# A change to a kernel

A Trainium2 kernel in raw Bass. Each change is traced through the code before it is run; then its result is given, and at the end why.

## The inputs

From the reference program:

~~~python
kernel_name = 'mk_gnn_preln_d4_gnn_r8_0139c0'
~~~

The reference program's inputs, by name, type and shape:

~~~text
x: float32 [12500, 64]
src: int32 [212500]
dst: int32 [212500]
edge_attr_16: float32 [212500, 16]
edge_attr_64: float32 [212500, 64]
L0_gnn_We_w: float32 [64, 64]
L0_gnn_We_b: float32 [64]
L0_gnn_eps: float32 [1, 1]
L0_gnn_W1: float32 [64, 128]
L0_gnn_b1: float32 [128]
L0_gnn_W2: float32 [128, 64]
L0_gnn_b2: float32 [64]
L1_gnn_W_m1: float32 [144, 64]
L1_gnn_b_m1: float32 [64]
L1_gnn_W_m2: float32 [64, 64]
L1_gnn_b_m2: float32 [64]
L1_gnn_W_u1: float32 [128, 64]
L1_gnn_b_u1: float32 [64]
L1_gnn_W_u2: float32 [64, 64]
L1_gnn_b_u2: float32 [64]
L1_gnn_gamma: float32 [64]
L1_gnn_beta: float32 [64]
L2_gnn_theta_w: float32 [64, 64]
L2_gnn_theta_b: float32 [64]
L2_gnn_phi_w: float32 [64, 64]
L2_gnn_phi_b: float32 [64]
L3_gnn_ws0: float32 [64, 128]
L3_gnn_wn0: float32 [64, 128]
L3_gnn_b0: float32 [128]
L3_gnn_ws1: float32 [128, 128]
L3_gnn_wn1: float32 [128, 128]
L3_gnn_b1: float32 [128]
L3_gnn_ws2: float32 [128, 64]
L3_gnn_wn2: float32 [128, 64]
L3_gnn_b2: float32 [64]
~~~

## The kernel

This version passes the check below. Parts that the changes do not touch are left out, as marked.

~~~python
import numpy as np
import concourse.bass as bass
from concourse import mybir
from contextlib import ExitStack
N = 12500
E = 212500
D = 64
H = 128
P = 128
LN_EPS = 1e-5
U = 16
HALF = U // 2
NT = -(-E // (P * U)) * U
NIT = NT // U
FULL = 100
QUADS = FULL // 4 - 1
ROW_TILES = 2 * QUADS
TAIL = -(-E // P) - FULL * U - ROW_TILES
ROW_AT = 0
GATHERS = FULL * U + TAIL
LATE = QUADS * 4 * U
QROWS = P // 2
assert 0 < TAIL < U
CHUNKS = -(-N // P)
ROWS = CHUNKS * P
COLS = ROWS + P
C7 = 7
NLOOP = CHUNKS // C7
NC = C7 * P
NF = C7 * D
# ... lines 31 to 52 left out
def gnn(nc, x_in, src_in, dst_in, next_in, dstrow_in, prevrow_in, ea_in, ef_in, pack_in, out):
    ctx = ExitStack()
    with ctx:
        def sb(name, shape, dt=F32):
            return ctx.enter_context(nc.sbuf_tensor(name, shape, dt))
        def sem(name):
            return ctx.enter_context(nc.semaphore(name))
        widths = [D, D, D, D, H, D]
        table = [nc.dram_tensor(f"table{k}", (ROWS, w), F32).ap() for k, w in enumerate(widths)]
        table_nm = [t.rearrange("(p c) f -> p (c f)", p=P) for t in table]
# ... lines 63 to 71 left out
        x_nm = sb("x_nm", [P, CHUNKS * D])
        h_nm = sb("h_nm", [P, CHUNKS * D])
        src_idx = sb("src_idx", [P, NT + U], I32)
# ... lines 75 to 100 left out
        def bank(b, n=512, o=0, rows=P):
            return PS[0:rows, b * 512 + o:b * 512 + o + n]
        def n3(ap):
            return ap.rearrange("p (c f) -> p c f", c=C7)
        msg_f, rest, S_f = arena[:, 0:U * H], arena[:, U * D:AR - U * P], arena[:, AR - U * P:AR]
        S = S_f.rearrange("p (t w) -> p t w", t=U)
        gathered = [sem(f"gathered{j}") for j in range(U)]
        phase = sem("phase")
        phases = dict(sp=0, act=0, pool=0, dve=0, pe=0)
        def hold(eng):
            eng.nop(nofuse=True)
        def arrive(eng, who):
            phases[who] += 1
            eng.drain().then_inc(phase, 1)
        def barrier(eng, who):
            arrive(eng, who)
            eng.wait_ge(phase, 5 * phases[who])
# ... lines 118 to 120 left out
        class Pass:
            def __init__(self, k, name, rows):
                self.k, self.rows, self.width = k, rows, widths[k]
                self.msg = (msg_f[:, 0:U * self.width]).rearrange("p (t f) -> p t f", t=U)
                self.idx_ready = [sem(f"{name}_idx_ready{h}") for h in range(2)]
                self.s_ready = sem(f"{name}_s_ready")
                self.first = ROW_TILES if k > 2 else 0
                self.summed = sem(f"{name}_summed")
                self.used = self.summed
                self.added = sem(f"{name}_added")
        PL0, PL1, PL2, PL3a, PL3b, PL3c = (Pass(k, n, r) for k, (n, r) in enumerate(
            [("l0", P), ("l1", D + 1), ("l2", D), ("l3a", D), ("l3b", H), ("l3c", D)]))
# ... lines 133 to 135 left out
        for ps, n in ((PL3a, "l3a"), (PL3b, "l3b"), (PL3c, "l3c")):
# ... lines 137 to 139 left out
        PL1.used = sem("l1_used")
        PL2.used = sem("l2_used")
        def acc_slot(T, rows):
            return bank((2, 3, 6, 7)[T % 4], P, 0, rows)
        def late_slot(t, rows):
            return bank(6 + t // 4 % 2, P, t % 4 * P, rows)
        def late_slots(who, stages, eng, body, tiles, more):
            for stage in stages:
                stage.start(eng, who)
            at = LATE
            for k in range(NLOOP + more):
                if k < NLOOP:
                    tiles(at, slot_at(k))
                    at = slot_at(k)
                body(k)
        def turn_of(k, late):
            return k - late if 0 <= k - late < NLOOP else None
        row_f = arena[:, U * H:AR - U * P]
        row_msg = row_f[:, 0:2 * H].rearrange("p (h f) -> p h f", h=2)
        row_S = row_f[:, 2 * H:2 * H + 2 * P].rearrange("p (h w) -> p h w", h=2)
        row_at = {who: row_f[0:1, 4 * P + k * P:5 * P + k * P].bitcast(I32).rearrange("p (h r) -> p h r", h=2)
                  for k, who in enumerate(("sp", "act"))}
        rows_of = {"sp": range(0, QROWS), "act": range(QROWS, P)}
        row_engine = {"sp": mybir.EngineType.SP, "act": mybir.EngineType.Activation}
        row_idx_in = {who: [sem(f"{who}_row_idx_in{h}") for h in range(2)] for who in ("sp", "act")}
        def row_numbers_in(eng, who, n, h):
            r = rows_of[who]
            eng.dma_start(row_at[who][:, h, :], row_idx[bass.ds(n, 1), r[0]:r[-1] + 1]
                          ).then_inc(row_idx_in[who][h], 16)
        def row_loads(eng, ps, who, h, quarter):
            at = slice(quarter * 16, quarter * 16 + 16)
            _, rows = nc.values_load_multi_w_load_instructions(
                row_at[who][:, h, at], engines=[row_engine[who]], min_val=0, max_val=ROWS - 1,
                skip_runtime_bounds_check_because="src holds node numbers below N, turned into rows of the table")
            for p, r in zip(rows_of[who][at], rows):
                eng.dma_start(row_msg[p:p + 1, h, 0:ps.width], table[ps.k][bass.ds(r, 1), :]
                              ).then_inc(ps.rows_landed[h], 16)
        def row_turn(eng, ps, who, q, h, between=None):
            eng.wait_ge(rows_summed[h], q + ps.turns + 1)
            eng.wait_ge(row_idx_in[who][h], q * 16 + (ps.k - 3) * (QUADS + 1) * 16 + 16)
            hold(eng)
            for quarter in range(4):
                row_loads(eng, ps, who, h, quarter)
                if quarter == 3:
                    row_numbers_in(eng, who, q * 2 + h + 2, h)
                if between:
                    between(quarter)
        def row_numbers_done(eng, ps, who):
            for h in range(2):
                eng.wait_ge(row_idx_in[who][h], (ps.k - 2) * (QUADS + 1) * 16)
        def pool_gathers_rows(pool, ps):
            def four(i, g, js):
                pool.wait_ge(ps.used, i * U + 4 * g + 4)
                if g % 2 == 0:
                    pool.wait_ge(ps.idx_ready[g // 2], i * 16 + 16)
                hold(pool)
                for j in js:
                    pool.indirect_dma_start(
# ... lines 198 to 208 stand in the diff
                for g in range(4):
                    pool.wait_ge(used, i * n + (g + 1) * q)
                    if g % 2 == 0:
                        pool.wait_ge(ps.idx_ready[g // 2], i * 16 + 16)
                    hold(pool)
                    for j in range(4 * g, 4 * g + 4):
                        pool.indirect_dma_start(
                            out=ps.msg[:, j, :], out_offset=None, in_=table[ps.k],
                            in_offset=bass.IndirectOffsetOnAxis(ap=idxw[:, j:j + 1], axis=0)
                        ).then_inc(gathered[j], 16)
        def idx_in(sp, ps, i, half):
            sp.dma_start(idxw[:, half * HALF:(half + 1) * HALF], src_idx[:, bass.ds(i * U + ps.first + half * HALF, HALF)]
                         ).then_inc(ps.idx_ready[half], 16)
# ... lines 222 to 224 left out
        def next_idx_summed(sp, ps, i, half):
            sp.wait_ge(ps.summed, i * U + half * HALF + HALF + U)
            hold(sp)
            idx_in(sp, ps, i + 1, half)
        def tile_landed(eng, ps, i, j):
            eng.wait_ge(gathered[j], i * 16 + (landed_before[ps.k][j] + 1) * 16)
# ... lines 231 to 233 left out
        def dve_bases(columns):
            _, b = nc.values_load_multi_w_load_instructions(
# ... lines 236 to 239 left out
        def dve_s(dve, ps, i, column, js, numbers=None):
# ... lines 241 to 245 left out
        def dve_add(dve, ps, b, i, js, first=0):
            for j in js:
                dve.wait_ge(ps.summed, i * U + j + 1 + U)
# ... lines 249 to 271 left out
        out_stored = sem("out_stored")
# ... lines 273 to 295 left out
        class Stage:
            def __init__(self, name, on=None, turns=NLOOP, **steps):
                self.steps = {who: names.split() for who, names in steps.items()}
                on = on or {}
                self.sem = {who: on[who].sem[who] if who in on else sem(f"{name}_{who}") for who in steps}
                self.base = {who: on[who].end[who] if who in on else 0 for who in steps}
                self.end = {who: self.base[who] + (turns + 1) * len(names) for who, names in self.steps.items()}
                self.told = {who: 0 for who in steps}
            def start(self, eng, who):
                if who in self.sem:
                    eng.sem_inc(self.sem[who], len(self.steps[who]))
            def done(self, ins, who, name):
                names = self.steps[who]
                assert names[self.told[who] % len(names)] == name, (who, name)
                self.told[who] += 1
                ins.then_inc(self.sem[who], 1)
            def after(self, eng, i, *whos):
                for what in whos:
                    who, name = what.rstrip("<").split(".")
                    k = len(self.steps[who])
                    ahead = 0 if what.endswith("<") else k
                    eng.wait_ge(self.sem[who], i * k + self.base[who] + ahead + self.steps[who].index(name) + 1)
        def skewed(eng, who, stages, body, count=NLOOP):
# ... lines 319 to 327 left out
            barrier(eng, who)
        NORM = "{0}sum {0}centred {0}sumsq {0}var {0}rstd {0}normed"
        AX0 = Stage("ax0", turns=NLOOP // 2, dve=NORM.format("") + " tab", act="squared std")
        AX1 = Stage("ax1", turns=NLOOP // 2, dve=NORM.format("") + " tab", act="squared std", sp="stored")
        AY = Stage("ay", turns=NLOOP // 2, pe="HT0 HT1", act="hT0 hT1")
        B0 = Stage("b0", pe="Z", act="zT", pool="zero xb", on=dict(pe=AY, act=AX0))
        B1 = Stage("b1", pe="O", dve="x", on=dict(dve=AX0))
        BY = Stage("by", act="squared std", dve=NORM.format(""), pool="even odd", on=dict(act=AX1, dve=AX1))
        BT = Stage("bt", pe="HT TAB", act="hT hT2 tab", sp="stored", on=dict(act=AY))
        C0 = Stage("c0", pe="H1T RU", act="hc hc2 agT h1T h1T2 rT rT2", pool="zero hb", on=dict(pe=B0, act=B0, pool=B0))
        C1 = Stage("c1", pe="O", act="vsquared vstd", dve="v0 v " + NORM.format("v"), pool="scaled shifted x",
                   on=dict(pe=B1, act=BY, dve=B1, pool=BY))
        CY = Stage("cy", act="squared std", dve="sum centred sumsq var rstd normed2 normed", on=dict(act=BT, dve=BY))
        CT = Stage("ct", pe="HT THPH", act="hT hT2", on=dict(pe=BT))
        CU = Stage("cu", act="tab", dve="diff", sp="stored")
        D0 = Stage("d0", act="aggc", pool="zero", on=dict(act=C0, pool=C0))
        D1 = Stage("d1", pe="T", dve="y keep kept", pool="clear x", on=dict(pe=C0, dve=C1, pool=C1))
# ... lines 345 to 356 stand in the diff
        tb2_f = arena[:, AR - NC:AR]
        tb2 = tb2_f.rearrange("p (h c f) -> p h c f", h=2, c=C7)
        hc, xc, sq, hs, tb, vv = (n3(a) for a in (hc_f, xc_f, sq_f, hs_f, tb_f, v_f))
# ... lines 360 to 368 stand in the diff
            return bass.ds(i * NC, NC)
        NA = C7 // 2 * P + P
        NB = NC - NA
        OA = NA // P * D
        (c_hc, c_uT, c_r, c_xc_f, c_sq_f, c_hs_f, c_hT, c_tb_f, c_v_f, c_vn_f, c_h1, c_xv_f, c_sv_f, c_hb_f, c_deg
         ) = carve(NF, NC, NA, NF, NF, NF, NA, NF, NF, NF, NA, NF, NF, NF, P)
        c_xc, c_sq, c_hs, c_tb, c_v, c_vn, c_xv, c_sv, c_hb = (
            n3(a) for a in (c_xc_f, c_sq_f, c_hs_f, c_tb_f, c_v_f, c_vn_f, c_xv_f, c_sv_f, c_hb_f))
        def half_of(c):
            return (0, c) if c < NA // P else (D, c - NA // P)
        in_pairs = (0, 4, 1, 5, 2, 6, 3)
        def halves():
            return [(0, 512), (512, NC)]
        def chunk(c, n=P):
            return slice(c * n, (c + 1) * n)
        s_tab = {lp: sem(f"rows_stored{n}") for n, lp in enumerate((AX1, BT, CU, DY, E2, F4))}
        block = ctx.enter_context(nc.Block())
        @block.sync
        def _(sp):
            sp.dma_start(W[:, :], pack_in).then_inc(s_load_x, 16)
            sp.dma_start(x_nm[:, :], x_in).then_inc(s_load_x, 16)
            sp.dma_start(src_idx[:, 0:NT], src_in).then_inc(s_load, 16)
            sp.dma_start(base[:, 0:NT], dst_in[0:1, :]).then_inc(s_load, 16)
            for k, a in enumerate((dst_in, next_in, dstrow_in, prevrow_in, dst_in[0:1, :].to_broadcast([P, NT]))):
                sp.dma_start(big[:, k * NT:(k + 1) * NT].bitcast(I32), a).then_inc(s_load, 16)
            barrier(sp, "sp")
            def store_loop(lp, what, src, dst, n, count=NLOOP):
                with sp.Fori(0, count) as i:
                    lp.after(sp, i, what)
                    sp.dma_start(dst[:, bass.ds(i * n, n)], src).then_inc(s_tab[lp], 16)
                    sp.wait_ge(s_tab[lp], i * 16 + 16)
                    sp.sem_inc(lp.sem["sp"], 1)
            for lp in s_tab:
                lp.start(sp, "sp")
            store_loop(AX1, "dve.tab", a_tb_f, table_nm[0], 2 * NF, NLOOP // 2)
            barrier(sp, "sp")
            def attributes_in(i, h):
                sp.wait_ge(PL0.summed, i * U + (h + 1) * HALF)
                sp.dma_start(ea_f[:, h * HALF * D:(h + 1) * HALF * D],
                             ea_in[bass.ds((i * 2 + h) * P, P), :]).then_inc(ea_in_sem[h], 16)
                sp.dma_start(ef[0:16, h, :], ef_in[:, bass.ds((i * 2 + h) * HALF * P, HALF * P)]
                             ).then_inc(ef_in_sem[h], 16)
            def terms_out(i, h):
                sp.wait_ge(ew_sb, i * 2 + h + 3)
                sp.dma_start(ew_dram[bass.ds((i * 2 + h) * P, P), :], ews[:, h, :]).then_inc(ew_stored, 16)
                sp.wait_ge(ew_stored, i * 32 + h * 16 + 16)
                sp.sem_inc(ew_free, 1)
# ... lines 416 to 439 left out
            def first_idx(ps):
                idx_in(sp, ps, 0, 0)
                idx_in(sp, ps, 0, 1)
            first_idx(PL1)
            with sp.Fori(0, NLOOP) as i:
                BT.after(sp, i, "act.tab")
                sp.dma_start(table_nm[1][:, nf(i)], tb2_f[:, 0:NF]).then_inc(s_tab[BT], 16)
                sp.dma_start(dst_rows[:, bass.ds(i * C7, C7), :], n3(tb2_f[:, NF:2 * NF])).then_inc(s_tab[BT], 16)
                sp.wait_ge(s_tab[BT], i * 32 + 32)
                sp.sem_inc(BT.sem["sp"], 1)
            barrier(sp, "sp")
            def windows_in(i, h):
# ... lines 452 to 456 left out
                _, b = nc.values_load_multi_w_load_instructions(
                    base[0:1, bass.ds(i * U + h * HALF, HALF)], engines=[mybir.EngineType.SP], min_val=0, max_val=N,
                    skip_runtime_bounds_check_because="dst holds node numbers below N, the padding N")
                for t in range(HALF):
                    sp.dma_start(win[:, h * HALF + t, :], dst_dram[bass.ds(b[t], P), :]).then_inc(win_in[h], 16)
            def sent_terms_in(i, h):
                sp.wait_ge(PL1.used, i * 4 + h * 2 + 2)
                sp.dma_start(ewl[:, h, :], ew_dram[bass.ds((i * 2 + h) * P, P), :]).then_inc(ew_in_sem[h], 16)
# ... lines 465 to 480 left out
            def mask_in(i, h):
                sp.wait_ge(scanned, i * 4 + h * 2 + 2)
                sp.dma_start(mask[:, h, :], mask_dram[0:1, bass.ds((i * 2 + h) * HALF * P, HALF * P)]
# ... lines 484 to 486 left out
            with sp.Fori(1, NIT) as i:
# ... lines 488 to 490 left out
            barrier(sp, "sp")
            first_idx(PL3a)
            store_loop(DY, "dve.normed", hs_f, table_nm[3], NF)
            barrier(sp, "sp")
            def idx_pass(ps):
                row_numbers_in(sp, "sp", 0, 0)
                row_numbers_in(sp, "sp", 1, 1)
                with sp.Fori(0, QUADS) as q:
                    for h in range(2):
# ... lines 500 to 540 stand in the diff
        def _(pool):
            pool.memset(src_idx[:, NT:NT + U], 0).then_inc(s_zero, 1)
            pool.memset(base[:, NT:NT + HALF], 0).then_inc(s_zero, 1)
            pool.memset(rel[:, NT:NT + HALF], 0.0).then_inc(s_zero, 1)
            pool.memset(rel_end[:, NT:NT + HALF], 0.0).then_inc(s_zero, 1)
            pool.wait_ge(s_zero, 4)
            pool.memset(agg[D:P, :], 0.0).then_inc(s_zero, 1)
            pool.memset(agg[0:D, ROWS:COLS], 0.0).then_inc(s_zero, 1)
            pool.wait_ge(s_zero, 6)
            barrier(pool, "pool")
            barrier(pool, "pool")
            pool_gathers(pool, PL0, PL0.used, 1)
            barrier(pool, "pool")
            def on_pool(stage, i, name, ins):
                stage.done(ins, "pool", name)
                stage.after(pool, i, "pool." + name)
            def spread_row(name):
                return w(name).rearrange("p (c f) -> p c f", c=1).to_broadcast([P, C7, D])
# ... lines 559 to 574 left out
            def loop_c(k, x, v, y, t, u):
# ... lines 576 to 579 left out
                if x:
# ... lines 581 to 583 left out
                    C0.done(pool.tensor_tensor(c_hb, n3(h_nm[:, nf(k)]), spread_row("bu2"), ALU.add), "pool", "hb")
                if v:
# ... lines 586 to 589 left out
                    on_pool(C1, n, "x", pool.tensor_tensor(x_nm[:, nf(n)], c_vn_f, x_nm[:, nf(n)], ALU.add))
            skewed(pool, "pool", (C0, C1, CY, CT, CU), loop_c)
            pool_gathers(pool, PL2, PL2.used, 1)
            barrier(pool, "pool")
            def loop_d(k, x, v, y, t):
                if v:
                    on_pool(D1, k - 1, "clear", pool.tensor_copy(kept, w("zero").to_broadcast([P, NF])))
                if x:
                    D0.after(pool, k, "act.aggc")
                    on_pool(D0, k, "zero", pool.tensor_copy(agg[0:D, ncol(k)], w("zero")[0:D].to_broadcast([D, NC])))
                if v:
                    D1.after(pool, k - 1, "dve.kept")
                    on_pool(D1, k - 1, "x", pool.tensor_tensor(x_nm[:, nf(k - 1)], kept, x_nm[:, nf(k - 1)], ALU.add))
            skewed(pool, "pool", (D0, D1, DY, DT), loop_d)
            pool_gathers_rows(pool, PL3a)
            arrive(pool, "pool")
            pool.wait_ge(s_tab[E2], 16 * NLOOP)
            pool_gathers_rows(pool, PL3b)
            arrive(pool, "pool")
            pool.wait_ge(s_tab[F4], 16 * NLOOP)
            pool_gathers_rows(pool, PL3c)
            barrier(pool, "pool")
        @block.scalar
        def _(act):
            def copy(lp, i, name, dst, src, *waits, func=ACT.Copy, **kw):
                lp.after(act, i, *waits)
                lp.done(act.activation(dst, src, func, **kw), "act", name)
            def norm_parts(lp, i, pre=""):
                copy(lp, i, pre + "squared", sq_f, xc_f, f"dve.{pre}centred", func=ACT.Square)
                copy(lp, i, pre + "std", stat[:, 3], stat[:, 2], f"dve.{pre}var", func=ACT.Sqrt)
            barrier(act, "act")
            def loop_a(k, x, y):
                if x:
                    for h, lp in enumerate((AX0, AX1)):
                        copy(lp, k, "squared", a_sq[:, h], a_xc[:, h], "dve.centred", func=ACT.Square)
                    copy(AX0, k, "std", stat[:, 3], stat[:, 2], "dve.var", func=ACT.Sqrt)
                    copy(AX1, k, "std", stat1[:, 3], stat1[:, 2], "dve.var", func=ACT.Sqrt)
                if y:
                    for h in range(2):
                        copy(AY, k - 1, f"hT{h}", agg[0:D, ncol((k - 1) * 2 + h)], bank(2 * h, NC, rows=D),
                             f"pe.HT{h}", scale=one_eps[0:D, :])
            AX0.start(act, "act")
            skewed(act, "act", (AX1, AY), loop_a, NLOOP // 2)
# ... lines 633 to 636 left out
            act.sem_inc(ew_sb, 2)
# ... lines 638 to 641 left out
            def split_copy(lp, i, name, dst, b, *waits, **kw):
                copy(lp, i, name, dst[:, 0:NB], bank(b, NB), *waits, **kw)
# ... lines 644 to 662 left out
            act.sem_inc(spread, 2)
            act.sem_inc(relued, 2)
# ... lines 665 to 674 left out
            def relu_sums(i, g):
                act.wait_ge(PL1.used, i * 4 + g + 5)
                act.wait_ge(PL1.summed, i * U + 4 * g + 4)
                act.activation(msg1[:, 4 * g:4 * g + 4, 0:D],
                               pre[:, g % 2, :].rearrange("p (t f) -> p t f", t=4), ACT.Relu).then_inc(relued, 1)
# ... lines 680 to 723 left out
            def back_copy(i, g):
                act.wait_ge(back_t, i * 4 + g + 3)
                act.wait_ge(PL2.summed, i * U + 4 * g + 12)
                act.activation(back[:, g % 2, :], bank(4 + g % 2, 4 * D), ACT.Copy).then_inc(back_sb, 1)
            act.sem_inc(back_sb, 2)
# ... lines 729 to 732 left out
            def loop_d(k, x, v, y, t):
# ... lines 734 to 736 left out
                if y:
                    copy(DY, m, "squared", sq_f, xc_f, "dve.centred", func=ACT.Square)
                if x:
                    if v:
                        D1.after(act, k - 1, "pe.T")
                    copy(D0, k, "aggc", aggc[0:D], agg[0:D, ncol(k)], func=ACT.Identity, bias=w("thb"))
                if y:
                    copy(DY, m, "std", stat[:, 3], stat[:, 2], "dve.var", func=ACT.Sqrt)
                if t:
                    copy(DT, r, "self", big[:, ncol(r)], bank(4, NC), "pe.SELF")
            def row_pass(ps):
                row_numbers_in(act, "act", 0, 0)
                row_numbers_in(act, "act", 1, 1)
                with act.Fori(0, QUADS) as q:
                    for h in range(2):
                        row_turn(act, ps, "act", q, h)
                row_numbers_done(act, ps, "act")
            def no_tiles(frm, to):
                pass
            skewed(act, "act", (D0, D1, DY, DT), loop_d)
# ... lines 757 to 784 stand in the diff
            barrier(act, "act")
            row_pass(PL3c)
            barrier(act, "act")
        @block.vector
        def _(dve):
            count = [0]
            def setup(ins):
                count[0] += 1
                ins.then_inc(s_setup, 1)
                dve.wait_ge(s_setup, count[0])
            def chain(lp, i, name, ins):
                lp.done(ins, "dve", name)
                lp.after(dve, i, "dve." + name)
            def norm_centre(lp, i, src, pre="", xc=xc, stat=stat):
                chain(lp, i, pre + "sum", dve.reduce_sum(stat[:, 0], src, AX.X))
                chain(lp, i, pre + "centred", dve.scalar_tensor_tensor(
                    out=xc, in0=stat[:, 0].to_broadcast([P, C7, D]), scalar=-1.0 / D, in1=src, op0=ALU.mult,
# ... lines 802 to 806 left out
            def norm_scale(lp, i, dst, pre="", relu=True, xc=xc, stat=stat):
# ... lines 808 to 810 left out
                if relu:
                    ins = dve.scalar_tensor_tensor(out=dst, in0=xc, scalar=0.0, in1=rstd.to_broadcast([P, C7, D]),
                                                   op0=ALU.max, op1=ALU.mult)
                else:
                    ins = dve.tensor_tensor(dst, xc, rstd.to_broadcast([P, C7, D]), ALU.mult)
# ... lines 816 to 834 left out
                    chain(lp, k, "tab", dve.tensor_tensor(a_tb[:, h], a_hs[:, h], bcast("we_b"), ALU.add))
            dve.wait_ge(s_load, 7 * 16)
            dst, nxt, dstrow, prevrow, base_b = (big[:, k * NT:(k + 1) * NT].bitcast(I32) for k in range(5))
# ... lines 838 to 847 left out
            def sum_pass(ps):
                dve.sem_inc(ps.added, 4)
# ... lines 850 to 857 left out
            def row_sums_pass(ps):
# ... lines 859 to 870 left out
                def row_add(q, h, done):
                    b = dve_bases(bass.ds(q * 2 + ROW_AT + h, 1))
                    dve.wait_ge(rows_summed[h], q + ps.turns + 2)
                    dve.wait_ge(ps.added, done + 4)
# ... lines 875 to 888 left out
                dve.sem_inc(ps.added, 4)
                if ps is PL3a:
                    dve.sem_inc(rows_added[0], 1)
                    dve.sem_inc(rows_added[1], 1)
# ... lines 893 to 900 left out
            def late_adds(ps):
                def tiles(frm, to):
                    for t in range(frm, to):
                        if t == frm or t % U == 0:
                            n = min(U - t % U, to - t)
                            b, t0 = dve_bases(slice(ps.first + t, ps.first + t + n)), t
                        dve.wait_ge(ps.summed, min(t // 4 * 4 + 4, GATHERS) + U)
                        dve.wait_ge(ps.added, t + 4)
                        win = agg[0:ps.rows, bass.ds(b[t - t0], P)]
                        dve.tensor_tensor(out=win, in0=late_slot(t, ps.rows), in1=win, op=ALU.add).then_inc(ps.added, 1)
                        if t + HALF < GATHERS:
                            dve_s(dve, ps, t // U, rel, [t % U + HALF], w("iota"))
                return tiles
# ... lines 914 to 957 left out
            dve.sem_inc(PL1.added, 4)
            dve.sem_inc(PL1.used, 4)
            def edge_sums(i, g):
# ... lines 961 to 969 left out
                dve.tensor_tensor(pre[:, g % 2, :], pre[:, g % 2, :],
                                  msg_f[:, 4 * g * D:4 * (g + 1) * D], ALU.add).then_inc(PL1.used, 1)
# ... lines 972 to 1023 left out
            dve.sem_inc(PL2.added, 4)
            dve.sem_inc(scanned, 4)
            def scan(i, g):
                dve.wait_ge(PL2.used, i * U + 4 * g + 4 + U)
# ... lines 1028 to 1037 left out
            def loop_d(k, x, v, y, t):
# ... lines 1039 to 1042 left out
                if v:
                    D1.after(dve, n, "pe.T")
                    chain(D1, n, "y", dve.tensor_tensor(v_f, bank(0, NF), h_nm[:, nf(n)], ALU.add))
                    chain(D1, n, "keep", dve.scalar_tensor_tensor(
                        out=hc, in0=vv, scalar=0.0, in1=no_in[:, bass.ds(n * C7, C7), :].to_broadcast([P, C7, D]),
                        op0=ALU.mult, op1=ALU.is_equal))
                if y:
                    norm_var(DY, m)
                if v:
                    D1.after(dve, n, "pool.clear")
                    hold(dve)
                    chain(D1, n, "kept", dve.copy_predicated(kept, hc_f.bitcast(I32), v_f))
                if y:
                    if t:
                        DT.after(dve, r, "pe.HT")
                    DY.after(dve, m, "sp.stored<")
                    norm_scale(DY, m, hs)
            skewed(dve, "dve", (D0, D1, DY, DT), loop_d)
            def mean_and_self(first, nextone, k):
                first.after(dve, k, "pe.M")
                chain(first, k, "mean", dve.tensor_tensor(
                    z_f.rearrange("p (c f) -> p c f", c=C7), bank(0, NC).rearrange("p (c f) -> p c f", c=C7),
                    rdeg[:, k * C7:(k + 1) * C7, :].to_broadcast([P, C7, H]), ALU.mult))
# ... lines 1066 to 1086 stand in the diff
                        late_v, n3(bank(0, NF)), rdeg[:, n * C7:(n + 1) * C7, :].to_broadcast([P, C7, D]), ALU.mult))
                    chain(GX, n, "sum", dve.tensor_tensor(late_v_f, late_v_f, big[:, nf(n)], ALU.add))
# ... lines 1089 to 1101 stand in the diff
            def mm(out_, lhsT, rhs, start=True, stop=True):
                return pe.matmul(out_, lhsT, rhs, start=start, stop=stop)
            def transposes(dst_bank, src3, rows_in, cols_in):
                hold(pe)
                for c in range(C7):
                    last = pe.transpose(bank(dst_bank, rows_in, c * rows_in, cols_in), src3(c),
                                        w("ident")[0:rows_in, 0:rows_in])
                return last
            barrier(pe, "pe")
            AY.start(pe, "pe")
            with pe.Fori(0, NLOOP // 2) as i:
                for h, lp in enumerate((AX0, AX1)):
                    lp.after(pe, i, "dve.normed")
                    AY.after(pe, i, f"act.hT{h}<")
                    AY.done(transposes(2 * h, lambda c, h=h: a_hs[:, h, c, :], P, D), "pe", f"HT{h}")
            barrier(pe, "pe")
            def sum_tiles(ps, i, js, message, waits=None):
                for j in js:
# ... lines 1120 to 1123 left out
                    mm(acc_slot(j, ps.rows), message(j), S[:, j, :]).then_inc(ps.summed, 1)
            pe.sem_inc(PL0.summed, U)
            pe.sem_inc(ew_free, 2)
            with pe.Fori(0, NIT) as i:
                for h in range(2):
# ... lines 1129 to 1134 left out
                    for j in range(h * HALF, (h + 1) * HALF):
# ... lines 1136 to 1139 left out
                        mm(acc_slot(j, P)[0:D], PL0.msg[:, j, :], S[:, j, :]).then_inc(PL0.summed, 1)
# ... lines 1141 to 1177 left out
            pe.sem_inc(PL1.summed, U)
            pe.sem_inc(pre_mm, 8)
            def dst_terms(i, g):
                pe.wait_ge(PL1.used, i * 4 + g + 3)
# ... lines 1182 to 1247 left out
            pe.sem_inc(PL2.used, U)
            pe.sem_inc(PL2.summed, U)
            pe.sem_inc(back_t, 2)
            def forth(i, g):
                pe.wait_ge(scanned, i * 4 + g + 3)
                for j in range(4 * g, 4 * g + 4):
                    tile_landed(pe, PL2, i, j)
                    hold(pe)
                    pe.transpose(bank(g % 2, P, j % 4 * P, D), PL2.msg[:, j, :], w("ident")).then_inc(PL2.used, 1)
# ... lines 1257 to 1297 left out
            def sage_pass(ps):
                def regular(i, js):
                    sum_tiles(ps, i, js, lambda j: ps.msg[:, j, :], waits=lambda j: tile_landed(pe, ps, i, j))
# ... lines 1301 to 1314 left out
                if ps is PL3a:
                    pe.sem_inc(ps.summed, U)
                    pe.sem_inc(rows_summed[0], 1)
                    pe.sem_inc(rows_summed[1], 1)
# ... lines 1319 to 1322 left out
            def late_sums(ps, then=None):
                def tiles(frm, to):
                    for t in range(frm, to):
                        tile_landed(pe, ps, t // U, t % U)
                        pe.wait_ge(ps.s_ready, t + 1)
                        if t % 4 == 0:
                            pe.wait_ge(ps.added, t + 4 if t == LATE else t)
                        mm(late_slot(t, ps.rows), ps.msg[:, t % U, :], S[:, t % U, :]).then_inc(ps.summed, 1)
                    if to == GATHERS and frm < to and then:
                        pe.wait_ge(ps.summed, GATHERS + U)
                        pe.sem_inc(then.summed, U)
                return tiles
            def all_added(ps, n):
                pe.wait_ge(ps.added, tiles_before(n, ROW_TILES) + 4)
                if n == 0:
# ... lines 1338 to 1340 left out
                    pe.wait_ge(ps.s_ready, LATE + HALF)
                hold(pe)
            def product(dst_bank, lhsT, weight):
                for c in range(C7):
                    last = mm(bank(dst_bank, H, c * H), lhsT[:, chunk(c)], w(weight))
                return last
            def slot_e(k):
                if (n := turn_of(k, 0)) is not None:
                    all_added(PL3a, n)
                    E1.after(pe, n, "dve.mean<")
                    E1.done(product(0, agg[0:D, n * NC:(n + 1) * NC], "wn0"), "pe", "M")
                if (n := turn_of(k, 3)) is not None:
                    E3.after(pe, n, "act.zT", "dve.self<")
                    E3.done(product(4, zT3, "ws1"), "pe", "SELF")
# ... lines 1355 to 1361 stand in the diff
                    F1.after(pe, n, "dve.mean<")
                    F1.done(product(0, agg[:, n * NC:(n + 1) * NC], "wn1"), "pe", "M")
                if (n := turn_of(k, 3)) is not None:
                    F3.after(pe, n, "act.zT")
                    F4.after(pe, n, "act.tab<", "dve.self<")
                    F3.done(product(4, zT3, "wns2"), "pe", "BOTH")
# ... lines 1368 to 1374 stand in the diff
                    GX.after(pe, n, "dve.mean<")
                    hold(pe)
                    for c in range(C7):
                        last = pe.transpose(bank(0, D, c * D), agg[0:D, n * NC + c * P:n * NC + (c + 1) * P],
                                            w("ident")[0:D, 0:D])
                    GX.done(last, "pe", "T")
            sage_pass(PL3a)
            late_slots("pe", (E1, E2, E3), pe, slot_e, late_sums(PL3a, PL3b), 3)
            barrier(pe, "pe")
            sage_pass(PL3b)
            late_slots("pe", (F1, F2, F3), pe, slot_f, late_sums(PL3b, PL3c), 3)
            barrier(pe, "pe")
            sage_pass(PL3c)
            late_slots("pe", (GX,), pe, slot_g, late_sums(PL3c), 0)
            barrier(pe, "pe")
def kernel(x, src, dst, edge_attr_16, edge_attr_64, L0_gnn_We_w, L0_gnn_We_b, L0_gnn_eps, L0_gnn_W1, L0_gnn_b1,
# ... lines 1391 to 1398 left out
    def tiles(v):
        return np.ascontiguousarray(v.reshape(NT, P).T)
# ... lines 1401 to 1445 left out
~~~

## The check

Each version is built for the chip and then run in the instruction-level simulator with its race detector on. The run must end, and the outputs must be finite and agree with the reference within bounds. A version can fail by a data race, a semaphore race, a deadlock, NaN or inf, wrong values, a read of memory that it has not written, or a refusal by the build. The simulator fills memory that was never written with NaN and refuses most reads of bytes that still belong to an earlier tile.

## Change 1, to the kernel above

~~~diff
--- before.py
+++ after.py
@@ -198,11 +198,19 @@
                         out=ps.msg[:, j, :], out_offset=None, in_=table[ps.k],
                         in_offset=bass.IndirectOffsetOnAxis(ap=idxw[:, j:j + 1], axis=0)
                     ).then_inc(gathered[j], 16)
-            with pool.Fori(0, FULL) as i:
+            with pool.Fori(0, LATE // U) as i:
                 for g in range(4):
                     four(i, g, range(4 * g, 4 * g + 4))
-            for g in range(-(-TAIL // 4)):
-                four(FULL, g, range(4 * g, min(4 * g + 4, TAIL)))
+            late_gathers(pool, ps, ps.used, LATE, GATHERS)
+        def late_gathers(pool, ps, used, frm, to):
+            for t in range(frm, to):
+                if t % 4 == 0:
+                    pool.wait_ge(used, t + 4)
+                    hold(pool)
+                pool.indirect_dma_start(
+                    out=ps.msg[:, t % U, :], out_offset=None, in_=table[ps.k],
+                    in_offset=bass.IndirectOffsetOnAxis(ap=src_idx[:, ps.first + t:ps.first + t + 1], axis=0)
+                ).then_inc(gathered[t % U], 16)
         def pool_gathers(pool, ps, used, unit):
             n, q = U // unit, 4 // unit
             with pool.Fori(0, NIT) as i:
@@ -345,12 +353,12 @@
         DY = Stage("dy", act="squared std", dve=NORM.format(""), sp="stored", on=dict(act=C1, dve=CY))
         DT = Stage("dt", pe="HT SELF", act="hT self", on=dict(pe=C1, act=CY))
         E1 = Stage("e1", pe="M", dve="mean sum", act="zero", on=dict(pe=D1, dve=D1, act=D0))
-        E2 = Stage("e2", pe="ZT", act="z", sp="stored", on=dict(pe=DT, act=DY))
+        E2 = Stage("e2", pe="ZT", act="z", on=dict(pe=DT, act=DY))
         E3 = Stage("e3", pe="SELF", act="zT", dve="self", on=dict(pe=CT, act=CT, dve=CU))
         F1 = Stage("f1", pe="M", dve="mean sum", act="zero", on=dict(pe=E1, dve=E1, act=E1))
         F2 = Stage("f2", pe="ZT", act="z", on=dict(pe=E2, act=E2))
         F3 = Stage("f3", pe="BOTH", act="zT", on=dict(pe=E3, act=E3))
-        F4 = Stage("f4", act="tab", dve="self", sp="stored", on=dict(dve=E3))
+        F4 = Stage("f4", act="tab", dve="self", on=dict(dve=E3))
         GX = Stage("gx", pe="T", dve="mean sum x")
         (hc_f, uT, zT, xc_f, sq_f, hs_f, hT, tb_f, v_f, r1) = carve(
             NF, NC, NC, NF, NF, NF, NC, NF, NF, NC)
@@ -360,9 +368,10 @@
         a_xc, a_sq, a_hs, a_tb = (a.rearrange("p (h c f) -> p h c f", h=2, c=C7) for a in carve(*[2 * NF] * 4))
         a_tb_f = arena[:, 6 * NF:8 * NF]
         aggc, kept = uT, zT[:, 0:NF]
-        z_f, zs_f, zr_f, zT3 = (h_nm[:, k * NC:(k + 1) * NC] for k in range(4))
-        late_tb, late_v_f = n3(h_nm[:, 4 * NC:4 * NC + NF]), h_nm[:, 0:NF]
-        zr = zr_f.rearrange("p (c f) -> p c f", c=C7)
+        z_f, zs_f, zT3, *zr_f = (h_nm[:, k * NC:(k + 1) * NC] for k in range(5))
+        late_tb_f = [h_nm[:, 5 * NC + k * NF:5 * NC + (k + 1) * NF] for k in range(2)]
+        late_v_f = h_nm[:, 0:NF]
+        zr = [n3(a) for a in zr_f]
         def nf(i):
             return bass.ds(i * NF, NF)
         def ncol(i):
@@ -500,41 +509,30 @@
                         row_turn(sp, ps, "sp", q, h,
                                  lambda c: next_idx_summed(sp, ps, q * 4 + h * 2 + c // 2, c % 2))
                 row_numbers_done(sp, ps, "sp")
-            def late_idx(ps, then=None):
-                def tiles(frm, to):
-                    for t in range(frm, to):
-                        if t % HALF == HALF - 1 and t < FULL * U:
-                            next_idx_summed(sp, ps, t // U, t % U // HALF)
-                    if to == GATHERS and then:
-                        sp.wait_ge(ps.summed, GATHERS + U)
-                        first_idx(then)
-                return tiles
+            def late_idx(ps, then):
+                for h in range(2):
+                    sp.wait_ge(ps.idx_ready[h], LATE // U * 16 + 16)
+                sp.wait_ge(ps.summed, LATE + U)
+                first_idx(then)
             def store(stage, what, n, src, dst, width):
                 stage.after(sp, n, what)
                 sp.dma_start(dst[:, n * width:(n + 1) * width], src).then_inc(s_tab[stage], 16)
-                sp.wait_ge(s_tab[stage], n * 16 + 16)
-                sp.sem_inc(stage.sem["sp"], 1)
-            def slot_e(k):
-                n = turn_of(k, 3)
-                if n is not None:
-                    store(E2, "act.z", n, zr_f, table_nm[4], NC)
-            def slot_f(k):
-                n = turn_of(k, 5)
-                if n is not None:
-                    store(F4, "act.tab", n, late_tb, table_nm[5], NF)
-            def slot_g(k):
-                n = turn_of(k, 2)
-                if n is not None:
-                    GX.after(sp, n, "dve.x")
-                    sp.dma_start(out[:, n * NF:(n + 1) * NF], x_nm[:, n * NF:(n + 1) * NF]).then_inc(out_stored, 16)
             idx_pass(PL3a)
-            late_slots("sp", (), sp, slot_e, late_idx(PL3a, PL3b), 3)
+            late_idx(PL3a, PL3b)
+            for n in range(NLOOP):
+                store(E2, "act.z", n, zr_f[n % 2], table_nm[4], NC)
+            sp.wait_ge(s_tab[E2], 16 * NLOOP)
             barrier(sp, "sp")
             idx_pass(PL3b)
-            late_slots("sp", (), sp, slot_f, late_idx(PL3b, PL3c), 5)
+            late_idx(PL3b, PL3c)
+            for n in range(NLOOP):
+                store(F4, "act.tab", n, late_tb_f[n % 2], table_nm[5], NF)
+            sp.wait_ge(s_tab[F4], 16 * NLOOP)
             barrier(sp, "sp")
             idx_pass(PL3c)
-            late_slots("sp", (), sp, slot_g, late_idx(PL3c), 2)
+            for n in range(NLOOP):
+                GX.after(sp, n, "dve.x")
+                sp.dma_start(out[:, n * NF:(n + 1) * NF], x_nm[:, n * NF:(n + 1) * NF]).then_inc(out_stored, 16)
             sp.wait_ge(out_stored, 16 * NLOOP)
             barrier(sp, "sp")
         @block.gpsimd
@@ -757,28 +755,43 @@
             row_pass(PL3a)
             def cleared(stage, n):
                 copy(stage, n, "zero", agg[:, n * NC:(n + 1) * NC], w("zero").to_broadcast([P, NC]), "pe.M")
+            def features_e(n):
+                E1.after(act, n, "dve.sum")
+                if n > 1:
+                    E2.after(act, n - 1, "pe.ZT<")
+                    act.wait_ge(s_tab[E2], 16 * (n - 1))
+                copy(E2, n, "z", zr_f[n % 2], zs_f, func=ACT.Relu)
             def slot_e(k):
+                if k >= NLOOP and (n := turn_of(k, 1)) is not None:
+                    features_e(n)
                 if (n := turn_of(k, 3)) is not None:
                     E2.after(act, n, "pe.ZT")
                     copy(E3, n, "zT", zT3, bank(2, NC), "pe.SELF<")
-                if (n := turn_of(k, 2)) is not None:
-                    E1.after(act, n, "dve.sum")
-                    copy(E2, n, "z", zr_f, zs_f, "pe.ZT<", "sp.stored<", func=ACT.Relu)
+                if k < NLOOP and (n := turn_of(k, 1)) is not None:
+                    features_e(n)
                 if (n := turn_of(k, 1)) is not None:
                     cleared(E1, n)
             late_slots("act", (E1, E2, E3), act, slot_e, no_tiles, 3)
             barrier(act, "act")
             row_pass(PL3b)
+            def features_f(n):
+                F1.after(act, n, "dve.sum")
+                if n > 1:
+                    F2.after(act, n - 1, "pe.ZT<")
+                copy(F2, n, "z", zr_f[n % 2], zs_f, func=ACT.Relu)
             def slot_f(k):
+                if k >= NLOOP and (n := turn_of(k, 1)) is not None:
+                    features_f(n)
+                if (n := turn_of(k, 4)) is not None:
+                    F3.after(act, n, "pe.BOTH")
+                    if n > 1:
+                        act.wait_ge(s_tab[F4], 16 * (n - 1))
+                    copy(F4, n, "tab", n3(late_tb_f[n % 2]), n3(bank(4, NC))[:, :, 0:D])
                 if (n := turn_of(k, 3)) is not None:
                     F2.after(act, n, "pe.ZT")
                     copy(F3, n, "zT", zT3, bank(2, NC), "pe.BOTH<")
-                if (n := turn_of(k, 4)) is not None:
-                    F3.after(act, n, "pe.BOTH")
-                    copy(F4, n, "tab", late_tb, n3(bank(4, NC))[:, :, 0:D], "sp.stored<")
-                if (n := turn_of(k, 2)) is not None:
-                    F1.after(act, n, "dve.sum")
-                    copy(F2, n, "z", zr_f, zs_f, "pe.ZT<", func=ACT.Relu)
+                if k < NLOOP and (n := turn_of(k, 1)) is not None:
+                    features_f(n)
                 if (n := turn_of(k, 1)) is not None:
                     cleared(F1, n)
             late_slots("act", (F1, F2, F3, F4), act, slot_f, no_tiles, 4)
@@ -1066,21 +1079,21 @@
                 nextone.after(dve, k, "act.z<")
                 chain(first, k, "sum", dve.tensor_tensor(zs_f, z_f, big[:, ncol(k)], ALU.add))
             def slot_e(k):
-                if (n := turn_of(k, 1)) is not None:
-                    mean_and_self(E1, E2, n)
-                if (n := turn_of(k, 3)) is not None:
+                if (n := turn_of(k, 4)) is not None:
                     E3.after(dve, n, "pe.SELF")
                     chain(E3, n, "self", dve.tensor_tensor(
                         n3(big[:, ncol(n)]), n3(bank(4, NC)), bcast("sb1", H), ALU.add))
+                if (n := turn_of(k, 0)) is not None:
+                    mean_and_self(E1, E2, n)
             def slot_f(k):
-                if (n := turn_of(k, 4)) is not None:
+                if (n := turn_of(k, 5)) is not None:
                     F4.after(dve, n, "act.tab")
                     chain(F4, n, "self", dve.tensor_tensor(
                         n3(big[:, nf(n)]), n3(bank(4, NC))[:, :, D:2 * D], bcast("sb2"), ALU.add))
-                if (n := turn_of(k, 1)) is not None:
+                if (n := turn_of(k, 0)) is not None:
                     mean_and_self(F1, F2, n)
             def slot_g(k):
-                if (n := turn_of(k, 1)) is not None:
+                if (n := turn_of(k, 0)) is not None:
                     late_v = n3(late_v_f)
                     GX.after(dve, n, "pe.T")
                     chain(GX, n, "mean", dve.tensor_tensor(
@@ -1089,13 +1102,13 @@
                     chain(GX, n, "x", dve.scalar_tensor_tensor(out=x_nm[:, nf(n)], in0=late_v_f, scalar=0.0,
                                                                in1=x_nm[:, nf(n)], op0=ALU.max, op1=ALU.add))
             row_sums_pass(PL3a)
-            late_slots("dve", (E1, E3), dve, slot_e, late_adds(PL3a), 3)
+            late_slots("dve", (E1, E3), dve, slot_e, late_adds(PL3a), 4)
             barrier(dve, "dve")
             row_sums_pass(PL3b)
-            late_slots("dve", (F1, F4), dve, slot_f, late_adds(PL3b), 4)
+            late_slots("dve", (F1, F4), dve, slot_f, late_adds(PL3b), 5)
             barrier(dve, "dve")
             row_sums_pass(PL3c)
-            late_slots("dve", (GX,), dve, slot_g, late_adds(PL3c), 1)
+            late_slots("dve", (GX,), dve, slot_g, late_adds(PL3c), 0)
             barrier(dve, "dve")
         @block.tensor
         def _(pe):
@@ -1355,7 +1368,7 @@
                 if (n := turn_of(k, 2)) is not None:
                     E2.after(pe, n, "act.z")
                     E3.after(pe, n, "act.zT<")
-                    E2.done(transposes(2, lambda c: zr[:, c, :], P, H), "pe", "ZT")
+                    E2.done(transposes(2, lambda c: zr[n % 2][:, c, :], P, H), "pe", "ZT")
             def slot_f(k):
                 if (n := turn_of(k, 0)) is not None:
                     all_added(PL3b, n)
@@ -1368,7 +1381,7 @@
                 if (n := turn_of(k, 2)) is not None:
                     F2.after(pe, n, "act.z")
                     F3.after(pe, n, "act.zT<")
-                    F2.done(transposes(2, lambda c: zr[:, c, :], P, H), "pe", "ZT")
+                    F2.done(transposes(2, lambda c: zr[n % 2][:, c, :], P, H), "pe", "ZT")
             def slot_g(k):
                 if (n := turn_of(k, 0)) is not None:
                     all_added(PL3c, n)
~~~

### Trace

1. The diff in order.
 - Pool: the gather loop shrinks from `FULL` to `LATE // U` turns, and `late_gathers` reads indices straight from `src_idx`.
 - E2 and F4 lose their `sp` step.
 - `h_nm` is re-carved: `zr_f` and `late_tb_f` become pairs.
 - SP: `late_idx` is replaced, and the stores become plain loops with no wait after each store.
 - ACT: z moves to lag 1, with new waits on `s_tab[E2]` and `s_tab[F4]`, and tab now comes before zT.
 - DVE: mean moves to lag 0, self to lags 4 and 5.
 - PE: the transposes read `zr[n % 2]`.

2. Constants. NT = 1664, NIT = 104, QUADS = 24, ROW_TILES = 48, TAIL = 1661-1600-48 = 13, GATHERS = 1613, LATE = 1536, NLOOP = 14, NC = 896, NF = 448.

3. Pool gathers. The loop runs 96 turns, tiles 0 to 1535. `late_gathers` covers 1536 to 1612 and reads columns 48+1536 = 1584 to 1660 of `src_idx`, which is 1680 wide. Those columns are loaded by `src_idx[:, 0:NT]`. DVE waits for `s_load` at `7 * 16` (that is every load issued on it so far) and later barriers follow, so the bytes are written. For slot reuse, `pool.wait_ge(used, t + 4)` at t = 1536 asks for 1540 = 16 preset + 1524 sums, so tiles 1520 to 1523 have been consumed. At t = 1612 it asks for 1616, meaning 1600 sums, and slot 12 (tile 1596) is free. This closes.

4. Index prefetch. `idx_pass` calls `next_idx_summed` for i up to 23*4+2+1 = 95, so the last load is turn 96, and each half has had 97 loads. `late_idx` waits for `LATE // U * 16 + 16` = 1552 = 97*16. It then waits for `summed` at 1552, which means that all 1536 gathers through `idxw` have been consumed, before `first_idx(then)` overwrites `idxw`. The counts agree. In PL3c no engine waits for the last prefetch itself; it writes bytes that nothing reads afterwards, and SP later issues the output stores on the same queue and waits for all of them.

5. Space in `h_nm`. Its width is 98*64 = 6272. Five NC blocks take 4480, and two NF blocks end at 4480+896 = 5376. `late_v_f` overlaps `z_f` only in pass c, after a barrier. This fits and is disjoint.

6. E schedule. At slot k, PE does M k, SELF k-3 and ZT k-2. ACT does zT k-3, z k-1 and zero k-1. DVE does self k-4, then mean and sum k. SELF k-3 needs self k-4, which is in the same DVE slot after tiles that PE has already summed. `sum` k needs z k-1, and z k-1 needs ZT k-3 from PE slot k-1. The last trips are z 13 at k = 14, SELF 13 at k = 16 and self 13 at k = 17, and the loop extras 3, 3 and 4 cover them. No cycle appears in E.

7. The reuse of `zr_f[n % 2]`. The SP lines are `stage.after(sp, n, what)` and then `sp.dma_start(...).then_inc(s_tab[stage], 16)`, with the old `sp.wait_ge(s_tab[stage], n * 16 + 16)` and the `sem_inc` removed. ACT waits `act.wait_ge(s_tab[E2], 16 * (n - 1))` before it overwrites the buffer of turn n-2. Can another store meet that wait?
 - n = 2: the wait is for 16. Store 0 (buffer 0) was issued after z 0, and store 1 (buffer 1) after z 1. z 1 waits only for `dve.sum`; with n = 1 there is no `s_tab` wait. So both stores can be in flight.
 - n = 7: the wait is for 96. Stores 5 and 6 can both be outstanding, and the sum of five stores plus pieces of 5 and 6 can reach 96.
 - n = 13: the wait is for 192, and the same holds for stores 11 and 12.
 
 The other wait there, `E2.after(act, n - 1, "pe.ZT<")`, orders PE's read of turn n-2 and not the DMA's.

8. Does the SP queue close this by order? The Trainium skill page on DMA says that completion is not FIFO per issuing engine. It also says that two in-flight DMAs sharing one semaphore let a wait for the earlier one pass on the later one's increments, and it calls for one semaphore per in-flight slot. So the 16 at n = 2 can consist of increments from store 0 and store 1 together. ACT may then write `zr_f[0]` while store 0 still reads it. Nothing else in the printed lines orders the two. The final `16 * NLOOP` waits on SP and Pool are totals and are sound; only the intermediate waits are ambiguous.

9. The same pattern in F. `act.wait_ge(s_tab[F4], 16 * (n - 1))` guards `late_tb_f[n % 2]`. Store n-1 can be issued right after tab n-1, while store n-2 is still running. The ambiguity is the same.

10. F schedule. PE at slot k does `F4.after(pe, n, "act.tab<", "dve.self<")` with n = k-3, so it needs self k-4. DVE now does self k-5 at slot k, so self k-4 falls in DVE slot k+1, after that slot's `tiles`. Those tiles wait for `ps.summed` from PE's tiles of slot k+1, and PE reaches these only after its body k. First case: at k = 4, BOTH 1 waits for self 0, which sits in DVE slot 5. If slot 5, or any later slot below 14, holds late tiles, PE and DVE wait on each other for ever. The definition of `slot_at`, which places the 77 late tiles, is left out. If all of them fell in slots 0 to 4 the cycle would not form. This is a strong second fault, but it comes in the F phase, after E, and it depends on unseen lines.

11. F on ACT. At slot k, tab k-4 needs BOTH k-4 from PE slot k-1, and zT k-3 needs BOTH k-4. z n no longer waits for its own store, which F does not need because only PE reads `zr` there, and ZT n-2 is awaited. That part closes. In GX, mean at lag 0 needs only T of the same slot, and x is stored after `dve.x`; this closes as well.

12. Weighing. The gathers, index counts, carving and E ordering close. The shared store semaphore with two stores in flight is visible in the printed lines, occurs first (in E, from n = 2) and does not depend on hidden code. The F cycle through `dve.self<` is likely, but later and subject to `slot_at`. The forecast is a semaphore race on `s_tab[E2]`, with a hang in F as the next candidate.

Verdict before the run: it fails with a semaphore race (chance of passing: 14 in 100).

### Result

The version failed with a semaphore race.

~~~text
SemaphoreRace: Activation (I-7179) waits for semaphore $220 rows_stored4 >= 16, which can be met by SP (I-1774) (incremented it to 16) and also by SP (I-1776) (incremented it to 32): on hardware the wait may pass after either.
~~~

## Trying a fix

Steps 7 and 8 found this: `rows_stored4` is `s_tab[E2]`, Activation's wait for 16 is the one at n = 2, and I-1774 and I-1776 are likely stores 0 and 1. Step 9's `s_tab[F4]` shares `store`, so waiting there for earlier stores mends both.

~~~diff
--- before.py
+++ after.py
@@ -517,4 +517,6 @@
             def store(stage, what, n, src, dst, width):
                 stage.after(sp, n, what)
+                if n:
+                    sp.wait_ge(s_tab[stage], n * 16)
                 sp.dma_start(dst[:, n * width:(n + 1) * width], src).then_inc(s_tab[stage], 16)
             idx_pass(PL3a)
~~~

Store n-1 is now issued only after all 16 * (n - 1) increments before it, so Activation's wait for that count can be met only by the stores through n-2. The new wait is on DMAs already issued and adds no cycle; both buffers and the final totals stay. The remaining risk is the F cycle through `dve.self<`: it forms if the unseen `slot_at` places late tiles in slot 5 or later, but 16 tiles a slot would end in slot 4. Chance of passing: 66 in 100.

The patched version deadlocked.

~~~text
DeadlockException: Deadlock detected!
simulate(): machine quiescent with 34 timeline(s) still parked — deadlock:
  Core 0: DVE waits for PE, PE waits for DVE.
  The program has branches, so an instruction said to be still to come may never run.
  Core 0: DVE is stuck at I-16820 (EventSemaphore, just before kernel.py:925): l3b_summed (Sem140) is 1576 and must be >= 1580. PE I-23934 (Matmult, kernel.py:1118) would add 1, but comes 16 instructions after I-23914, where PE is stuck; 52 more instructions would add to it.
  Core 0: PE is stuck at I-23914 (Matmult, kernel.
~~~

### A second try, on top of the first

The race on `s_tab[E2]` is gone, and the F cycle of step 10 that it hid now shows. DVE needs `l3b_summed` 1580 and has 1576, that is 1560 tiles beyond the preset of 16. The next sum comes 16 instructions after the Matmult at which PE is stuck; the message is cut there. In body k, PE's BOTH k-3 waits by `dve.self<` for self k-4. `turn_of(k, 5)` puts that in DVE slot k+1, behind tiles that PE sums only after body k. So the forecast's 16 tiles a slot was wrong: late tiles go on past slot 4. A repair can put self k-4 before the tiles of slot k+1. Lag 4 does so, as before the change and as E has it; mean stays at lag 0.

~~~diff
--- before.py
+++ after.py
@@ -1089,5 +1089,5 @@
                     mean_and_self(E1, E2, n)
             def slot_f(k):
-                if (n := turn_of(k, 5)) is not None:
+                if (n := turn_of(k, 4)) is not None:
                     F4.after(dve, n, "act.tab")
                     chain(F4, n, "self", dve.tensor_tensor(
@@ -1108,5 +1108,5 @@
             barrier(dve, "dve")
             row_sums_pass(PL3b)
-            late_slots("dve", (F1, F4), dve, slot_f, late_adds(PL3b), 5)
+            late_slots("dve", (F1, F4), dve, slot_f, late_adds(PL3b), 4)
             barrier(dve, "dve")
             row_sums_pass(PL3c)
~~~

In DVE slot k, self k-4 needs tab k-4 of ACT slot k, which needs BOTH k-4 of PE slot k-1 and, at k = 14, sum 13 of DVE slot 13. Neither needs DVE body k, and PE sums tiles k before its body k, so the circle opens. Self 13 falls at k = 17, the last of 14 + 4 trips. E ran through with the same lags. What remains unproved is the rest of F and the last pass, which no run has reached. Chance of passing: 86 in 100.

The patched version passed the check.

The run confirms both repairs together in the simulator; the patched version was not run on a chip. The added SP wait cures the race but orders more than needed: two stores of one stage can no longer overlap, which the change had allowed. One semaphore per buffer would keep that overlap. Lag 4 breaks the F cycle and takes back only the later self. The 16 tiles a slot in the first forecast guessed at the left-out `slot_at`. The mending of `s_tab[F4]` was not tested alone.

## Why change 1 failed

One wait must not be met by different increments unless the uncounted one is ordered after the wait or after the counted ones. The DMA skill page gives the chip's reason: engines finish independently, so pieces of two stores can make up the count. A chip would be harmed too, since store 0 could carry turn 2's values into turn 0's rows of `table[4]`. The older kernel was protected by SP's wait after every store.

The second fault follows from program order: a step that another engine awaits must not stand behind work that needs what the other engine does only after that wait. In F, DVE's self at lag 4 kept that order before the change.

The trace in hindsight. The forecast named both faults in the order in which they appeared. Steps 7 and 8 decided the first, with the exact wait, 16 at n = 2. Step 10 decided the second. The printed part of the deadlock message does not name the count for which PE waits, and `slot_at` is left out. That PE waited for self, with late tiles in slot 5 or later, is inferred from the code, from the 53 sums still to come, and from the pass once self alone was moved.

Step 11 is false in "z n no longer waits for its own store": the old F line was `copy(F2, n, "z", zr_f, zs_f, "pe.ZT<", func=ACT.Relu)`, which had no store wait to lose; only E's z had `"sp.stored<"`. Its conclusion about that buffer stands.

Step 9's ambiguity on `s_tab[F4]` was never reported by a run. The patched version closes it through the shared `store`.

To carry over. When a change removes the wait after each DMA so that two stores overlap, check every intermediate wait on their shared semaphore: either each in-flight buffer gets its own semaphore, as the DMA skill page says, or the wait takes the total of all stores that can be in flight at it, or the next store is ordered after the earlier ones or after the wait itself, and then the overlap is lost. A total over all stores stays sound. When a change moves a step to a later slot, check what now stands before it in that engine's program.
